# A change to a kernel

A Trainium2 kernel in Tile. Each change is traced through the code before it is run; then its result is given, and at the end why.

## The reference

~~~python
import numpy as np
import jax
import jax.numpy as jnp
def _softmax(x, axis=-1):
    return jax.nn.softmax(x, axis=axis)
def _gelu(x):
    return jax.nn.gelu(x, approximate=True)
def _silu(x):
    return jax.nn.silu(x)
def _sigmoid(x):
    return jax.nn.sigmoid(x)
def _layernorm(x, axis=-1, eps=1e-5):
    m = jnp.mean(x, axis=axis, keepdims=True)
    v = jnp.var(x, axis=axis, keepdims=True)
    return (x - m) / jnp.sqrt(v + eps)
def _scatter_add(tgt, idx, src, axis=0):
    return tgt.at[idx].add(src)
def _segment_sum(src, seg, n):
    return jax.ops.segment_sum(src, seg, n)
kernel_name = 'mk_adj_resnorm_d2_adj_512_b29884'
def setup_inputs(seed: int = 0):
    np.random.seed(seed)
    _w = jnp.asarray
    def _rec_inputs():
        import jax
        import jax.numpy as jnp
        _gk = jax.random.key(seed)
        x = -0.0005207 + 1.001 * jax.random.normal(jax.random.fold_in(_gk, 1), (4096, 512), jnp.float32)
        _a = jax.random.bernoulli(jax.random.fold_in(_gk, 2), 0.0078125, (4096, 4096))
        _af = _a.astype(jnp.float32)
        adj = _af
        return x, adj
    x, adj = _rec_inputs()
    def _L0_gnn_setup():
        import jax, jax.numpy as jnp
        import numpy as np
        N = 4096
        IN = 512
        D = 128
        H = 4
        SLOPE = 0.2
        NEG = -1e+30
        key = jax.random.key(seed)
        ks = jax.random.split(key, 8)
        stdv = 1.0 / np.sqrt(H * D)
        inputs = jax.random.normal(ks[0], (N, IN), jnp.float32)
        adjacency = jax.random.randint(ks[1], (N, N), 0, 2).astype(jnp.float32)
        weight = jax.random.uniform(ks[2], (IN, H * D), jnp.float32, -stdv, stdv)
        weight_u = jax.random.uniform(ks[3], (H, D, 1), jnp.float32, -1.0, 1.0)
        weight_v = jax.random.uniform(ks[4], (H, D, 1), jnp.float32, -1.0, 1.0)
        bias = jax.random.uniform(ks[5], (1, H * D), jnp.float32, -stdv, stdv)
        proj_w = jax.random.normal(ks[6], (IN, H * D), jnp.float32) * 0.02
        proj_b = jnp.zeros((H * D,), jnp.float32)
        return {'inputs': inputs, 'adjacency': adjacency, 'weight': weight, 'weight_u': weight_u, 'weight_v': weight_v, 'bias': bias, 'proj_w': proj_w, 'proj_b': proj_b}
    _L0_gnn_all = _L0_gnn_setup()
    _L0_gnn_in = {k: v for k, v in _L0_gnn_all.items() if k in ('weight', 'weight_u', 'weight_v', 'bias', 'proj_w', 'proj_b', )}
    del _L0_gnn_all
    def _L1_gnn_setup():
        import jax, jax.numpy as jnp
        import numpy as np
        N = 4096
        INPUT_DIM = 512
        KEY_DIM = 64
        OUT_DIM = 512
        N_HEADS = 8
        IDENTITY_BIAS = 0.01
        MASK_VAL = 1e+16
        def _xavier(key, shape, gain=np.sqrt(2.0)):
            std = gain * np.sqrt(2.0 / (shape[-2] + shape[-1]))
            return jax.random.normal(key, shape, dtype=jnp.float32) * np.float32(std)
        key = jax.random.key(seed)
        kx, ka, kk, kq, kv, ko = jax.random.split(key, 6)
        node_matrix = jax.random.normal(kx, (N, INPUT_DIM), dtype=jnp.float32)
        adjacency_matrix = jax.random.bernoulli(ka, 0.01, (N, N)).astype(jnp.float32)
        Wks = _xavier(kk, (N_HEADS, INPUT_DIM, KEY_DIM))
        Wqs = _xavier(kq, (N_HEADS, INPUT_DIM, KEY_DIM))
        Wvs = _xavier(kv, (N_HEADS, INPUT_DIM, KEY_DIM))
        Wo = _xavier(ko, (N_HEADS, KEY_DIM, OUT_DIM))
        return {'node_matrix': node_matrix, 'adjacency_matrix': adjacency_matrix, 'Wks': Wks, 'Wqs': Wqs, 'Wvs': Wvs, 'Wo': Wo}
    _L1_gnn_all = _L1_gnn_setup()
    _L1_gnn_in = {k: v for k, v in _L1_gnn_all.items() if k in ('Wks', 'Wqs', 'Wvs', 'Wo', )}
    del _L1_gnn_all
    return {
        "x": x,
        "adj": adj,
        "L0_gnn_weight": _L0_gnn_in["weight"],
        "L0_gnn_weight_u": _L0_gnn_in["weight_u"],
        "L0_gnn_weight_v": _L0_gnn_in["weight_v"],
        "L0_gnn_bias": _L0_gnn_in["bias"],
        "L0_gnn_proj_w": _L0_gnn_in["proj_w"],
        "L0_gnn_proj_b": _L0_gnn_in["proj_b"],
        "L1_gnn_Wks": _L1_gnn_in["Wks"],
        "L1_gnn_Wqs": _L1_gnn_in["Wqs"],
        "L1_gnn_Wvs": _L1_gnn_in["Wvs"],
        "L1_gnn_Wo": _L1_gnn_in["Wo"],
    }
def reference(x, adj, L0_gnn_weight, L0_gnn_weight_u, L0_gnn_weight_v, L0_gnn_bias, L0_gnn_proj_w, L0_gnn_proj_b, L1_gnn_Wks, L1_gnn_Wqs, L1_gnn_Wvs, L1_gnn_Wo):
    import jax
    import jax.numpy as jnp
    def _L0_gnn_ref(inputs, adjacency, weight, weight_u, weight_v, bias, proj_w, proj_b):
        import jax, jax.numpy as jnp
        import numpy as np
        N = 4096
        IN = 512
        D = 128
        H = 4
        SLOPE = 0.2
        NEG = -1e+30
        support = (inputs @ weight).reshape(N, H, D).transpose(1, 0, 2)
        f1 = jnp.einsum('hnd,hdo->hn', support, weight_u)[:, None, :]
        f2 = jnp.einsum('hnd,hdo->hn', support, weight_v)[:, :, None]
        logits = f1 + f2
        w = jnp.where(logits >= 0, logits, SLOPE * logits)
        masked = w * adjacency[None]
        mask = masked != 0
        z = jnp.where(mask, masked, NEG)
        attn = jax.nn.softmax(z, axis=-1) * mask
        out = jnp.einsum('hij,hjd->hid', attn, support)
        out = out.transpose(1, 0, 2).reshape(N, H * D)
        out = out + bias
        out = out + inputs @ proj_w + proj_b
        return out
    def _L1_gnn_ref(node_matrix, adjacency_matrix, Wks, Wqs, Wvs, Wo):
        import jax, jax.numpy as jnp
        import numpy as np
        N = 4096
        INPUT_DIM = 512
        KEY_DIM = 64
        OUT_DIM = 512
        N_HEADS = 8
        IDENTITY_BIAS = 0.01
        MASK_VAL = 1e+16
        def _xavier(key, shape, gain=np.sqrt(2.0)):
            std = gain * np.sqrt(2.0 / (shape[-2] + shape[-1]))
            return jax.random.normal(key, shape, dtype=jnp.float32) * np.float32(std)
        n = node_matrix.shape[0]
        kd = Wks.shape[-1]
        eye = jnp.eye(n, dtype=node_matrix.dtype)
        adj = jnp.maximum(adjacency_matrix, eye)
        q = jnp.einsum('nd,hdk->hnk', node_matrix, Wqs)
        k = jnp.einsum('nd,hdk->hnk', node_matrix, Wks)
        v = jnp.einsum('nd,hdk->hnk', node_matrix, Wvs)
        scores = jnp.einsum('hqk,hmk->hqm', q, k) * kd ** (-0.5)
        scores = scores + IDENTITY_BIAS * eye - MASK_VAL * (1.0 - adj)
        att = jax.nn.softmax(scores, axis=-1)
        return jnp.einsum('hqm,hmk,hko->qo', att, v, Wo)
    x = _layernorm(x + _L0_gnn_ref(x, adj, L0_gnn_weight, L0_gnn_weight_u, L0_gnn_weight_v, L0_gnn_bias, L0_gnn_proj_w, L0_gnn_proj_b), axis=-1)
    x = _layernorm(x + _L1_gnn_ref(x, adj, L1_gnn_Wks, L1_gnn_Wqs, L1_gnn_Wvs, L1_gnn_Wo), axis=-1)
    return x
~~~

## The kernel

This version passes the check below. Parts that the changes do not touch are left out, as marked.

~~~python
from contextlib import ExitStack
import concourse.bass as bass
import concourse.tile as tile
from concourse import mybir
from concourse.masks import make_identity
from concourse._compat import with_exitstack
F32 = mybir.dt.float32
BF16 = mybir.dt.bfloat16
I32 = mybir.dt.int32
F8 = mybir.dt.float8e4
AF = mybir.ActivationFunctionType
ALU = mybir.AluOpType
AX = mybir.AxisListType
DRAM = bass.MemoryType.DRAM
PSUM = bass.MemoryType.PSUM
P = 128
# ... lines 17 to 29 left out
    def at(self, steps, fn):
        self.todo.append((self.n + steps, fn))
    def step(self):
        self.n += 1
        due = [fn for n, fn in self.todo if n <= self.n]
        self.todo = [(n, fn) for n, fn in self.todo if n > self.n]
        for fn in due:
            fn()
# ... lines 38 to 57 left out
):
    nc = tc.nc
    N, D = x.shape
    H0, D0, _ = weight_u.shape
    H1, _, KD = wks.shape
    NT = N // P
    NG = NT // 4
    KC = D // P
    PW = 1024
    NP = N // PW
# ... lines 68 to 71 left out
    small = ctx.enter_context(tc.tile_pool(name="gsmall", bufs=3))
# ... lines 73 to 147 left out
                        "sums": small.tile([P, heads, NP], F32, name="sums"),
# ... lines 149 to 167 left out
    with tc.tile_pool(name="l0", bufs=1) as l0:
# ... lines 169 to 171 left out
        with tc.tile_pool(name="l0s", bufs=2) as sp, \
                tc.tile_pool(name="l0sp", bufs=2, space=PSUM) as ps:
# ... lines 174 to 212 left out
                    base = sp.tile([P, D], F32, name="base")
# ... lines 214 to 223 left out
        with tc.tile_pool(name="l0w", bufs=2) as wp, \
                tc.tile_pool(name="l0r", bufs=LA + 2) as ring, \
                tc.tile_pool(name="l0p", bufs=1, space=PSUM) as ps:
# ... lines 227 to 261 left out
    with tc.tile_pool(name="l1", bufs=1) as l1:
# ... lines 263 to 266 left out
        with tc.tile_pool(name="l1s", bufs=2) as sp, \
                tc.tile_pool(name="l1sp", bufs=2, space=PSUM) as ps:
# ... lines 269 to 290 left out
                        nc.tensor.matmul(k_ps, w3["wk"][:, c, m * P:(m + 1) * P], xT[:, c, :],
                                         start=(c == 0), stop=(c == KC - 1))
# ... lines 293 to 295 left out
                        nc.tensor.matmul(q_ps, w3["wq"][:, c, m * P:(m + 1) * P], xT[:, c, :],
                                         start=(c == 0), stop=(c == KC - 1))
# ... lines 298 to 302 left out
                        nc.tensor.matmul(v_ps, xT[:, c, t * P:(t + 1) * P], w3["wv"][:, c, :],
                                         start=(c == 0), stop=(c == KC - 1))
                    nc.scalar.activation(v[:, 4 * g + t, :], v_ps, AF.Copy)
        with tc.tile_pool(name="l1w", bufs=2) as wp, \
                tc.tile_pool(name="l1r", bufs=LA + 2) as ring, \
                tc.tile_pool(name="l1p", bufs=1, space=PSUM) as ps:
# ... lines 309 to 386 left out
):
    nc = tc.nc
    N, D = x.shape
    H0, D0, _ = weight_u.shape
    H1, _, KD = wks.shape
    NT = N // P
    G = 512
    NG = N // G
    GT = G // P
    KC = D // P
# ... lines 397 to 401 left out
    W = 1024
    NW = N // W
    WT = W // P
    CJ = 4
    NCJ = NT // CJ
# ... lines 407 to 409 left out
    SQ = 32
    NQ = P // SQ
    HG = G // 2
# ... lines 413 to 416 left out
    small = main.enter_context(tc.tile_pool(name="small", bufs=6))
# ... lines 418 to 471 left out
    def wait_by_tile(name, bufs, **kw):
        return tc.tile_pool(name=name, bufs=bufs, reuse_waits="tile", **kw)
# ... lines 474 to 476 left out
    xp = right.enter_context(tc.tile_pool(name="xp", bufs=2, space=PSUM, side="right"))
    later = Later()
    order = (1, 5, 2, 6, 7, 3, 4)
    of_weights = {5: ((1, 0), (1, 1), ALU.add), 6: (5, (0, 0), ALU.subtract),
                  7: ((0, 0), (1, 0), ALU.subtract), 3: ((0, 1), 6, ALU.subtract)}
    of_features = {5: ((0, 1), (0, 0), ALU.subtract), 6: ((1, 1), 5, ALU.subtract),
                   7: ((1, 1), (0, 1), ALU.subtract), 4: ((1, 0), 6, ALU.subtract)}
    plain_weights = {1: (0, 0), 2: (0, 1), 4: (1, 1), 7: (1, 0)}
    plain_features = {1: (0, 0), 2: (1, 0), 3: (1, 1)}
    with tc.tile_pool(name="l0", bufs=NG) as l0, \
            tc.tile_pool(name="l0t", bufs=NCJ) as adjT_p, \
            tc.tile_pool(name="l0w", bufs=2) as wp, \
            tc.tile_pool(name="op", bufs=6, space=PSUM) as op:
# ... lines 490 to 518 left out
        def load_fr(w, h):
            fr_t[w, h] = wp.tile([P, 2, W], F32, name="fr_t")
            src = fr_d[w]
# ... lines 522 to 547 left out
        with tc.tile_pool(name="l0s", bufs=2) as sp:
# ... lines 549 to 576 left out
            def factors(g, s4):
# ... lines 578 to 583 left out
                src = fs[g][:, 1].rearrange("p t h -> p h t")
                nc.scalar.activation(fr[:, 0], src, AF.Copy)
                nc.scalar.activation(fr[:, 1], src, AF.Exp, scale=1.0 - SLOPE)
                flat = fs[g].rearrange("p k t h -> p k (t h)")
# ... lines 588 to 592 left out
                for h in range(H0):
                    dst = s4[:, h] if h else s0
# ... lines 595 to 598 left out
                def rest():
# ... lines 600 to 603 left out
                    dst = fr_d[g * G // W][:, :, r0:r0 + G].rearrange(
# ... lines 605 to 611 left out
            beside = {}
# ... lines 613 to 622 left out
            early = {5: lambda: signs(0, 0, 0), 8: lambda: front(0, 0, 0), 9: lambda: front(0, 0, 1),
# ... lines 624 to 639 left out
            def combine_w(engine, kind, which):
# ... lines 641 to 644 left out
                for i in which:
                    dst, a, b = of[i]
# ... lines 647 to 654 left out
            x_s, sb = {}, {}
            def room(tag):
                if tag == "y_sb":
                    return sp.tile([P, G // SQ, P], F32, name="y_sb", bufs=3).rearrange(
# ... lines 659 to 693 left out
            tiles, base = {}, {}
# ... lines 695 to 703 left out
            def product(g, s4, kind, i):
                if i in (1, 5, 6, 7):
                    tiles[kind, i] = op.tile([P, G], F32, name="o_ps")
                out = tiles[kind, {2: 1, 3: 5, 4: 7}.get(i, i)]
                more = i in (2, 3, 4)
# ... lines 709 to 714 left out
                if i == 1:
                    if kind == "b":
                        for n in range(2):
                            base[n] = sp.tile([P, 2, D], F32, name="base", bufs=3)
# ... lines 719 to 725 left out
                u2, p5 = sb[kind, 1], sb[kind, 5]
                last = block_of(kind, s4, 1, 1)
# ... lines 728 to 741 left out
                if kind == "b" and i in (3, 4):
                    n = (3, 4).index(i)
                    engine = nc.vector if g == NG - 1 else nc.gpsimd
# ... lines 745 to 769 left out
            uv_ps = [xp.tile([P, H0, D0], F32, name="x_ps") for _ in range(2)]
            usual = [(kind, i) for i in (1, 5, 2, 6, 7, 3, 4) for kind in ("s", "b")]
            begin = [(kind, i) for kind in ("s", "b") for i in (1, 2, 5, 6, 7, 3, 4)]
            end = [(kind, i) for kind in ("s", "b") for i in (1, 5, 2, 6, 7, 3, 4)]
            for g in range(NG):
                fs[g] = l0.tile([P, 2, GT, H0], F32, name="f")
                s4 = sp.tile([P, H0, GT, W0], F32, name="s4")
                plan = end if g == NG - 1 else usual if g else begin
                todo = {}
                for k, (i, wait, n, m) in enumerate(
                        ((2, 1, 0, 0), (3, 0, 0, 1), (7, 3, 1, 1), (4, 0, 1, 0))):
                    todo.setdefault(plan.index(("s", i)) + wait if g else 7 + k, []).append((n, m))
                for k, (kind, i) in enumerate(plan):
# ... lines 783 to 799 left out
                    first = 0 if g else 10
# ... lines 801 to 813 left out
        turn_p = right.enter_context(wait_by_tile("turn", 2, side="right"))
        wk = turn_p.tile([P, KC, H1, KD], F32, name="wk", bufs=1)
# ... lines 816 to 834 left out
        def block(w, m, c):
            return w.rearrange("p c h k -> p c (h k)")[:, 2 * c:2 * c + 2,
                                                       m * D // 2:(m + 1) * D // 2]
        with wait_by_tile("l0v", 2) as vp:
            pools[1] = vp, vp
            def beside_unit(w, h, j):
# ... lines 841 to 855 left out
                if w + 1 < NW:
                    for c in range(NCJ):
                        first, step = (48, 8) if w else (50, 8)
# ... lines 859 to 873 left out
                elif u == NT + KC * NQ + CJ:
                    nc.vector.tensor_tensor(wk_low, block(wk, 1, 0), block(wk, 1, 1), op=ALU.add)
                elif u >= 2 * NT and u % CJ == 0:
# ... lines 877 to 883 left out
            def finish(w, h, o):
# ... lines 885 to 887 left out
                def invert(k):
                    width = min(BK, WT - k * BK)
                    den = small.tile([P, BK], F32, name="den")
                    nc.vector.tensor_scalar(den[:, 0:width], o[k][:, 0:width, D0], 1e-30, None,
                                            op0=ALU.max)
                    rinv[k] = small.tile([P, BK], F32, name="rinv")
                    nc.vector.reciprocal(rinv[k][:, 0:width], den[:, 0:width])
                def divide(t):
                    k, b = t // BK, t % BK
                    nc.scalar.activation(agg_t[w][:, t, h, :], o[k][:, b, 0:D0], AF.Copy,
                                         scale=rinv[k][:, b:b + 1])
                for k in range(len(o)):
                    later.at(2, lambda k=k: invert(k))
                for t in range(WT):
                    later.at(4 + t, lambda t=t: divide(t))
                    if h == H0 - 1:
                        later.at(5 + t, lambda t=t: add_base(w, t))
                        later.at(10 + 5 * t // 2 if w + 1 < NW else 12 + 2 * t,
                                 lambda t=t: close(w, t))
            def add_base(w, t):
                i = w * WT + t
                nc.gpsimd.dma_start(agg_t[w][:, t].rearrange("p h d -> p (h d)"),
                                    base_d[i // GT][:, i % GT, :], accum_op=ALU.add)
            def close(w, t):
# ... lines 912 to 914 left out
                def normalise():
                    nc.scalar.activation(y, y, AF.Identity, bias=nb, scale=rs)
                    nc.sync.dma_start(x1_d[i // GT][i % GT * P:(i % GT + 1) * P, :], y)
                later.at(5 if w + 1 < NW else 6, normalise)
            for n, (w, h, j) in enumerate(steps):
# ... lines 920 to 922 left out
                if j == 0:
                    o_t[w, h] = [op.tile([P, G], F32, name="o_ps")[:, 0:BK * W0].rearrange(
                        "p (b d) -> p b d", b=BK) for _ in range((WT + BK - 1) // BK)]
                o = o_t[w, h]
                p = p_t.pop((w, h, j))
                s = sup[w * H0 + h, j // GT][:, j % GT, :]
                for t in range(WT):
                    nc.tensor.matmul(o[t // BK][:, t % BK, :], p[:, t * P:(t + 1) * P], s,
                                     start=(j == 0 and t % BK == 0), stop=(j == NT - 1),
                                     skip_group_check=True)
                if j == NT - 1:
                    finish(w, h, o_t.pop((w, h)))
                later.step()
            for _ in range(2 + WT):
                later.step()
    with wait_by_tile("l1", 1) as l1, wait_by_tile("l1a", 2) as lp, \
# ... lines 939 to 941 left out
        kt, vt, qt, at, mdt, pt, pw, q_sum, o_t, o_sb, on_t = ({} for _ in range(11))
        def load_adjT(w, c):
            at[w, c] = lp.tile([P, CJ, W], F8, name="adjT1", bufs=NCJ + 3)
            nc.sync.dma_start(at[w, c], adjT_d[w][c])
        def mask(g, j):
            r = g * G % W
            return at[g * G // W, j // CJ][:, j % CJ, r:r + G]
        def finish_md(g, t):
            if t == 0:
                mdt[g] = lp.tile([P, GT, G], F32, name="md", bufs=1)
            nc.scalar.activation(mdt[g][:, t, :], mask(g, g * GT + t), AF.Copy)
            d = mdt[g][:, t, t * P:(t + 1) * P]
            nc.gpsimd.affine_select(out=d, in_=d, compare_op=ALU.not_equal, base=0,
                                    fill=1.0100501670841679, pattern=[[-1, P]],
                                    channel_multiplier=1)
        def load_kv(g, m, c):
            kt[g, m, c] = lp.tile([P, 2 * G], F32, name="k_sb", bufs=3)
            nc.sync.dma_start(kt[g, m, c], k_d[m][c].rearrange("p a r -> p (a r)"))
            vt[g, m, c] = lp.tile([P, CH, P], F32, name="v_sb", bufs=3)
            nc.sync.dma_start(vt[g, m, c], v_d[m][c])
        def load_q(g, m):
            qt[g, m] = lp.tile([P, G], F32, name="q_sb")
            nc.sync.dma_start(qt[g, m], q_d[m][g])
        def score(g, m, j):
            s = ps.tile([P, HP, G], F32, name="s_ps")
            a = j % CH * P
            k = kt[g, m, j // CH]
            for c in range(0, P, MS):
                for e in range(HP):
                    r = slice(e * KD, (e + 1) * KD)
                    nc.tensor.matmul(s[c:c + MS, e, :], k[r, a + c:a + c + MS],
                                     qt[g, m][r, :], start=True, stop=True)
            return s
        first = {}
        with wait_by_tile("l1s", 2) as sp:
            wq = sp.tile([P, KC, H1, KD], F32, name="wq", bufs=1)
            wv = sp.tile([P, KC, H1, KD], F32, name="wv", bufs=1)
            def load_all(dst, src):
                for c in range(KC):
                    for a in range(NQ):
                        load_w(dst, src, c, a)
            load_all(wq, wqs)
            def spare():
                return lp.tile([P, 2, 2, D // 2], F32, name="adjT1", bufs=NCJ + 3)
            wk_s, wq_s = [spare()], [spare() for _ in range(2)]
            wk_s = {5: wk_low, 6: wk_s[0][:, 0], 3: wk_s[0][:, 1], 7: block(wk, 1, 0)}
# ... lines 988 to 997 stand in the diff
                engine.tensor_tensor(sums[i], a, c, op=op)
# ... lines 999 to 1019 stand in the diff
                            for r in range(2):
                                for c in range(2):
                                    nc.tensor.matmul(
                                        half[:, r, :],
                                        x[:, c, (2 * n + r) * P:(2 * n + r + 1) * P], a[:, c, :],
                                        start=not more and r == 0 and c == 0, stop=c == 1,
                                        skip_group_check=True)
                        else:
                            for c in range(2):
# ... lines 1029 to 1034 stand in the diff
                        nc.scalar.activation(dst[:, k * n:(k + 1) * n], src, AF.Copy)
                def store(c, queue=nc.sync):
                    for n in range(2):
                        m, g = 2 * (int(c[0]) - 1) + n, 2 * pair + int(c[1]) - 1
                        if kind == "v":
                            queue.dma_start(
                                v_d[m][g // 2][:, g % 2 * GT:(g % 2 + 1) * GT, :],
                                out[c].rearrange("p (t d) -> p t d", t=GT)[
                                    :, :, n * P:(n + 1) * P])
                        else:
                            queue.dma_start(k_d[m][g // 2][:, g % 2, :] if kind == "k"
# ... lines 1046 to 1069 stand in the diff
                    elif i == 5:
                        copy(p5, t[i])
                    elif i == 2:
# ... lines 1073 to 1096 stand in the diff
                def bring(n):
                    load_x1(*halves[n], turn_p if pair % 2 else sp)
                def turn(n):
# ... lines 1100 to 1149 stand in the diff
        right.close()
        with wait_by_tile("l1w", 2) as wp, wait_by_tile("l1o", 1, space=PSUM) as op:
            NB = 3
            later = Later()
            pairs = [(g, m) for g in range(NG) for m in range(NP1)]
            units = [(g, m, j) for g, m in pairs for j in range(NT)]
            index = {u: n for n, u in enumerate(units)}
            diagonal = {index[g - 1, NP1 - 1, 0] + (g + 1) * GT + t: (g, t)
                        for g in range(1, NG) for t in range(GT)}
            def loads(u):
                n = index[u]
                g, m, j = u
                if j % CH == 0:
                    if n + CH < len(units):
                        g1, m1, j1 = units[n + CH]
                        if j1 == 0:
                            load_q(g1, m1)
                        if (g1, m1, j1 // CH) not in kt:
                            load_kv(g1, m1, j1 // CH)
                if m == NP1 - 1 and (g + 1) * G % W == 0 and g + 1 < NG and j % CJ == 0:
                    for c in ((0, 1) if j == 0 else (j // CJ + 1,) if j // CJ + 1 < NCJ else ()):
                        load_adjT((g + 1) * G // W, c)
                if n in diagonal:
                    finish_md(*diagonal[n])
            def scores(g, m, j):
                loads((g, m, j))
                return first[index[g, m, j]] if index[g, m, j] in first else score(g, m, j)
            def weigh(g, m, j, s):
                if index[g, m, j] not in first:
                    nc.scalar.activation(s, s, AF.Exp, scale=float(KD) ** -0.5)
                p = wp.tile([P, HP, G], F32, name="p1", bufs=18)
                keep = mdt[g][:, j % GT, :] if j // GT == g else mask(g, j)
                nc.vector.tensor_tensor(p, s, keep[:, None, :].to_broadcast([P, HP, G]),
                                        op=ALU.mult)
                pt[g, m, j] = pw[g, m, j] = p
            def add_up(g, m, j):
                if j % 2 == 0:
                    return
                a, b = pt.pop((g, m, j - 1)), pt.pop((g, m, j))
                i, n = j // 2, NT // 2
                at_end = (g, m) == pairs[-1]
                def first():
                    q_sum[g, m] = wp.tile([P, HP, G], F32, name="q_sum")
                    nc.gpsimd.tensor_tensor(q_sum[g, m], a, b, op=ALU.add)
                def add(p):
                    q = q_sum[g, m]
                    nc.gpsimd.tensor_tensor(q, q, p, op=ALU.add)
                if i == 0:
                    later.at(1, first)
                elif at_end and i >= n - 5:
                    last_sum.extend((a, b))
                elif i % 8 == 7:
                    later.at(2, lambda: add(a))
                    later.at(3, lambda: add(b))
                else:
                    later.at(2, lambda: nc.gpsimd.dma_start(a, b, accum_op=ALU.add))
                    later.at(5, lambda: add(a))
            last_sum = []
            def products(g, m, j):
# ... lines 1209 to 1211 left out
                p = pw.pop((g, m, j))
                v = vt[g, m, j // CH]
                for n in range(2):
                    r = slice(n * MS, (n + 1) * MS)
                    for e in range(HP):
                        c = slice(e * KD, (e + 1) * KD)
                        nc.tensor.matmul(o[c, n, :], v[r, j % CH, c], p[r, e, :],
                                         start=(j == 0), stop=(j == NT - 1))
            def all_sums(qs, s):
                for n, q in enumerate(qs):
                    for c in range(0, P, MA):
                        nc.tensor.matmul(s[c:c + MA, :], ones[:, 0:MA], q[:, c // KD, :],
                                         start=(n == 0), stop=(n == len(qs) - 1))
            GH = G // 2
            def places():
                return [(c, c // KD, slice(c // MA % 2 * GH, (c // MA % 2 + 1) * GH))
# ... lines 1228 to 1232 left out
            def divide(g, m, s):
                if m == 0:
                    on_t[g] = wp.tile([P, NP1, G], F32, name="on")
                n = index[g, m, 0] // NT
                den = wp.tile([P, GH], F32, name="den_h", bufs=1)
                nc.scalar.activation(den, s[:, 0:GH], AF.Copy, accum_out=total[:, n:n + 1])
                rh = wp.tile([P, GH], F32, name="r_h", bufs=1)
                r = wp.tile([P, G], F32, name="r1", bufs=1)
                def spread(c, e, half):
                    for a in range(e * KD, (e + 1) * KD, MA):
                        nc.scalar.activation(r[a:a + MA, half], rh[c:c + MA, :], AF.Copy)
                def rest():
                    nc.scalar.activation(den, rh, AF.Copy, accum_out=most[:, n:n + 1])
                    nc.gpsimd.tensor_tensor(on_t[g][:, m, :], o_sb.pop((g, m)), r, op=ALU.mult)
# ... lines 1247 to 1249 left out
                for t in range(GH // P):
                    later.at(1 + t, lambda t=t: invert(t))
                for k, place in enumerate(places()):
                    later.at(3 + k // 2, lambda place=place: spread(*place))
                later.at(6, rest)
            def divide_at_once(g, m, s):
                n = index[g, m, 0] // NT
                r = wp.tile([P, G], F32, name="r1", bufs=1)
                o = o_sb.pop((g, m))
# ... lines 1259 to 1272 left out
            def close1(g, t, s, wait=4):
# ... lines 1274 to 1280 left out
                later.at(wait, normalise)
# ... lines 1282 to 1286 left out
            last, y_t = [], {}
            def step(batch, extra_sum, extra_tile, wait=4):
                got = [scores(*u) for u in batch]
                if extra_tile and extra_tile not in y_t:
                    load_y(*extra_tile)
                if extra_sum or extra_tile:
                    extra = ps.tile([P, HP, G], F32, name="s_ps")
                if extra_sum:
                    half_sums(q_sum.pop(extra_sum), extra[:, 0, :])
                if extra_tile:
                    project(*extra_tile, extra[:, 1, :])
                for u, su in zip(batch, got):
                    weigh(*u, su)
                if extra_tile:
                    close1(*extra_tile, extra[:, 1, :], wait)
                if extra_sum:
                    divide(*extra_sum, extra[:, 0, :])
                for u in batch:
                    add_up(*u)
                for g, m, j in last:
                    products(g, m, j)
                for g, m, j in last:
                    if j == NT - 1:
                        o_sb[g, m] = wp.tile([P, G], F32, name="o_sb")
                        o = o_t.pop((g, m))
                        nc.scalar.activation(o_sb[g, m], o[:, 0, :], AF.Copy)
                        nc.vector.tensor_tensor(o_sb[g, m], o_sb[g, m], o[:, 1, :], op=ALU.add)
                last[:] = batch
                later.step()
            for n, (g, m) in enumerate(pairs):
                for js in per_pair if n + 1 < len(pairs) else last_pair:
                    whole = len(js) == NB
# ... lines 1319 to 1359 left out
def kernel(**inputs):
# ... lines 1361 to 1366 left out
    arrays, args = {}, []
    for name in _INS:
        a = _np.ascontiguousarray(inputs[name])
        arrays[f"in_{name}_dram"] = a
        args.append(nc.dram_tensor(f"in_{name}_dram", a.shape, _mybir.dt.from_np(a.dtype), kind="ExternalInput").ap())
    for i, (shape, dtype) in enumerate(_OUTS):
        dt = _mybir.dt.from_np(_np.dtype(dtype))
        args.append(nc.dram_tensor(f"out_{i}_dram", shape, dt, kind="ExternalOutput").ap())
# ... lines 1375 to 1379 left out
~~~

## The check

Each version is built for the chip and then run in the instruction-level simulator with its race detector on. The run must end, and the outputs must be finite and agree with the reference within bounds. A version can fail by a data race, a semaphore race, a deadlock, NaN or inf, wrong values, a read of memory that it has not written, or a refusal by the build. The simulator fills memory that was never written with NaN and refuses most reads of bytes that still belong to an earlier tile. Tile gives a tile its slot at its first write; tiles of one tag take their slots in the order in which the code first writes them, while other ready work may be reordered; a deadlock over slots is found when the kernel is built.

## Change 1, to the kernel above

~~~diff
--- before.py
+++ after.py
@@ -988,10 +988,48 @@
             wq_s = {5: wq_s[0][:, 0], 6: wq_s[0][:, 1], 3: wq_s[1][:, 0], 7: block(wq, 1, 0)}
             wv_s = {i: sp.tile([P, 2, D // 2], F32, name=f"wv_s{i}", bufs=1) for i in (5, 6, 3)}
             wv_s[7] = block(wv, 1, 0)
-            x_s = {i: spare().rearrange("p a b r -> p (a b r)").rearrange(
-                "p (c r) -> p c r", c=2) for i in of_features}
+            deep = (1, 5, 6, 7)
+            def flat():
+                return spare().rearrange("p a b r -> p (a b r)")
+            x_s, x2_s = {}, {}
+            for i in (1, 5, 6, 7, 4):
+                if i in deep:
+                    x2_s[i] = flat().rearrange("p (i r) -> p i r", i=4)
+                if i in (5, 6, 4):
+                    x_s[i] = flat().rearrange("p (c r) -> p c r", c=2)
+            abs_ = flat().rearrange("p (i r) -> p i r", i=2)
+            w2_s = {n: sp.tile([P, len(deep), 3, P], F32, name=f"w2_s{n}", bufs=1)
+                    for n in ("k", "q", "v")}
             def features(pair, c, n):
                 return xTs[2 * pair + n][:, 2 * c:2 * c + 2, :]
+            def of_x(pair, i):
+                if i in plain_features:
+                    return features(pair, *plain_features[i])
+                return features(pair, 0, 1) if i == 7 else x_s[i]
+            def of_w(w, sums, i):
+                return block(w, *plain_weights[i]) if i in plain_weights else sums[i]
+            def of_w2(kind, w, sums, i, k):
+                if k in plain_weights or k == 7:
+                    m, c = plain_weights.get(k, (1, 0))
+                    return of_w(w, sums, i)[:, c, m * P:(m + 1) * P]
+                return w2_s[kind][:, deep.index(i), (5, 6, 3).index(k), :]
+            def of_x2(pair, i, k):
+                if k in plain_features:
+                    c, n = plain_features[k]
+                    return of_x(pair, i)[:, c, n * HG:(n + 1) * HG]
+                return x2_s[i][:, (5, 6, 7, 4).index(k), :]
+            def combine_weights2(engine, kind, w, sums, i):
+                for k in (5, 6, 7, 3):
+                    a, c, op = of_weights[k]
+                    a, c = (of_w2(kind, w, sums, i, n) if isinstance(n, int) else
+                            of_w(w, sums, i)[:, n[1], n[0] * P:(n[0] + 1) * P] for n in (a, c))
+                    engine.tensor_tensor(of_w2(kind, w, sums, i, k), a, c, op=op)
+            def combine_features2(engine, pair, i):
+                for k in (5, 6, 7, 4):
+                    a, c, op = of_features[k]
+                    a, c = (of_x2(pair, i, n) if isinstance(n, int) else
+                            of_x(pair, i)[:, n[0], n[1] * HG:(n[1] + 1) * HG] for n in (a, c))
+                    engine.tensor_tensor(of_x2(pair, i, k), a, c, op=op)
             def combine_weights(engine, w, sums, i):
                 a, c, op = of_weights[i]
                 a, c = (sums[k] if isinstance(k, int) else block(w, *k) for k in (a, c))
@@ -999,21 +1037,23 @@
             def combine_features(engine, pair, i):
                 a, c, op = of_features[i]
                 a, c = (x_s[k] if isinstance(k, int) else features(pair, *k) for k in (a, c))
-                engine.tensor_tensor(x_s[i], a, c, op=op)
+                engine.tensor_tensor(of_x(pair, i), a, c, op=op)
             def take_out(name):
                 return lp.tile([P, 2 * G], F32, name=name, bufs=3)
-            def gemm(w, sums, kind, pair, beside):
+            def gemm(w, sums, kind, pair, beside, deep=()):
                 last = kind == "v" and pair == NG // 2 - 1
                 out = {}
                 for n, c in enumerate(("11", "22", "12", "21")):
                     out[c] = take_out("k_sb" if n % 2 else "v_sb")
-                u2, p5 = (sp.tile([P, 2 * G], F32, name=n, bufs=2) for n in ("u2", "p5"))
+                u2, p5 = (sp.tile([P, 2 * G], F32, name=n, bufs=1) for n in ("u2", "p5"))
                 def new():
                     return [ps.tile([P, HP, G], F32, name="s_ps").rearrange("p e r -> p (e r)")]
-                def product(i, t, more=False):
-                    a = block(w, *plain_weights[i]) if i in plain_weights else sums[i]
-                    x = features(pair, *plain_features[i]) if i in plain_features else x_s[i]
-                    for n in range(2):
+                def spread():
+                    return [xp.tile([P, GT, P], F32, name="x_ps").rearrange("p t r -> p (t r)")
+                            for _ in range(2)]
+                def product(i, t, more=False, ns=range(2)):
+                    a, x = of_w(w, sums, i), of_x(pair, i)
+                    for n in ns:
                         half = t[0][:, n * G:(n + 1) * G] if len(t) == 1 else t[n]
                         if kind == "v":
                             half = half.rearrange("p (t d) -> p t d", t=2)
@@ -1029,6 +1069,15 @@
                                 nc.tensor.matmul(half, a[:, c, n * P:(n + 1) * P], x[:, c, :],
                                                  start=not more and c == 0, stop=c == 1,
                                                  skip_group_check=True)
+                def small(i, k, dst, start):
+                    a, x = of_w2(kind, w, sums, i, k), of_x2(pair, i, k)
+                    if kind == "v":
+                        for r in range(2):
+                            nc.tensor.matmul(dst[:, r * P:(r + 1) * P], x[:, r * P:(r + 1) * P], a,
+                                             start=start and r == 0, stop=True,
+                                             skip_group_check=True)
+                    else:
+                        nc.tensor.matmul(dst, a, x, start=start, stop=True, skip_group_check=True)
                 def copy(dst, t):
                     n = 2 * G // len(t)
                     for k, src in enumerate(t):
@@ -1046,24 +1095,70 @@
                                               else q_d[m][g], out[c][:, n * G:(n + 1) * G])
                 def pool(dst, a, c, op):
                     nc.gpsimd.tensor_tensor(dst, a, c, op=op)
-                def add(dst, t):
+                def add(dst, t, base):
                     n = 2 * G // len(t)
                     for k, src in enumerate(t):
                         part = slice(k * n, (k + 1) * n)
-                        nc.vector.tensor_tensor(dst[:, part], src, u2[:, part], op=ALU.add)
-                t = {}
-                for i in order:
-                    if i == (7 if last else 1 if kind == "k" and pair == 0 else 0):
-                        t[i] = [xp.tile([P, GT, P], F32, name="x_ps").rearrange(
-                            "p t r -> p (t r)") for _ in range(2)]
-                    elif i in (1, 5, 6, 7):
-                        t[i] = new()
+                        nc.vector.tensor_tensor(dst[:, part], src, base[:, part], op=ALU.add)
+                def shape(a):
+                    return a.rearrange("p (t d) -> p t d", t=2) if kind == "v" else a
+                def part(a, n, r):
+                    if kind == "v":
+                        return a.rearrange("p (t d) -> p t d", t=GT)[:, 2 * r:2 * r + 2,
+                                                                    n * P:(n + 1) * P]
+                    return a[:, n * G + r * HG:n * G + (r + 1) * HG]
+                def sum_(dst, a, c):
+                    nc.vector.tensor_tensor(dst, a, c, op=ALU.add)
+                held = {}
+                def begin(i, dst, base):
+                    t = new()[0]
+                    q = [t[:, k * HG:(k + 1) * HG] for k in range(4)]
+                    for k, at, start in ((1, 0, True), (5, 1, False), (6, 3, True), (7, 2, False)):
+                        small(i, k, q[at], start)
+                    ab = abs_[:, (1, 5, 6, 7).index(i) % 2]
+                    nc.scalar.activation(ab, t[:, 0:G], AF.Copy)
+                    v2, p5s = ab[:, 0:HG], ab[:, HG:G]
+                    if base is None:
+                        sum_(v2, q[3], v2)
+                        sum_(part(dst, 1, 1), shape(q[2]), shape(v2))
+                    else:
+                        sum_(q[3], q[3], v2)
+                        if kind == "v":
+                            both, b = (a.rearrange("p (r t d) -> p r t d", r=2, t=2)[:, :, :, P:]
+                                       for a in (dst, base))
+                            sum_(both, b, shape(q[3])[:, None].to_broadcast([P, 2, 2, P]))
+                            sum_(part(dst, 0, 1), shape(q[3]), part(base, 0, 1))
+                        else:
+                            both, b = (a[:, HG:].rearrange("p (k r) -> p k r", k=3)
+                                       for a in (dst, base))
+                            sum_(both, b, q[3][:, None].to_broadcast([P, 3, HG]))
+                        sum_(part(dst, 1, 1), shape(q[2]), part(dst, 1, 1))
+                    pool(part(dst, 1, 1), part(dst, 1, 1), shape(p5s), ALU.add)
+                    held[i] = t, q, v2, dst, base
+                def end(i):
+                    t, q, v2, dst, base = held.pop(i)
+                    for k, at in ((2, 0), (3, 1), (4, 2)):
+                        small(i, k, q[at], False)
+                    if base is None:
+                        nc.scalar.activation(part(dst, 0, 0), shape(q[0]), AF.Copy)
+                    else:
+                        sum_(part(dst, 0, 0), shape(q[0]), part(base, 0, 0))
+                    if kind == "v":
+                        for at, n, r in ((1, 0, 1), (2, 1, 0)):
+                            sum_(part(dst, n, r), shape(q[at]),
+                                 shape(v2) if base is None else part(dst, n, r))
+                    else:
+                        src, to = t[:, HG:3 * HG], dst[:, HG:3 * HG]
+                        if base is None:
+                            src, to = (a.rearrange("p (k r) -> p k r", k=2) for a in (src, to))
+                            sum_(to, src, v2[:, None].to_broadcast([P, 2, HG]))
+                        else:
+                            sum_(to, src, to)
+                def whole(i):
+                    if i in (1, 5, 6, 7):
+                        t[i] = spread() if i == 1 and kind == "k" and pair == 0 else new()
                     else:
                         t[i] = t[{2: 1, 3: 5, 4: 7}[i]]
-                    if i == 4 and last:
-                        for n in range(3):
-                            first[n] = score(0, 0, n)
-                            nc.scalar.activation(first[n], first[n], AF.Exp, scale=float(KD) ** -0.5)
                     product(i, t[i], more=i in (2, 3, 4))
                     if i == 1:
                         copy(u2, t[i])
@@ -1073,24 +1168,64 @@
                         copy(out["11"], t[i])
                         store("11")
                     elif i == 6:
-                        add(u2, t[i])
+                        add(u2, t[i], u2)
                     elif i == 7:
-                        add(out["22"], t[i])
+                        add(out["22"], t[i], u2)
                         pool(out["22"], out["22"], p5, ALU.add)
                         later.at(1, lambda: store("22"))
+                    else:
+                        c = "12" if i == 3 else "21"
+                        add(out[c], t[i], u2)
+                        store(c)
+                def halved(i, phase):
+                    if phase == 0:
+                        begin(i, {1: u2, 5: p5, 6: u2, 7: out["21"]}[i], u2 if i in (6, 7) else None)
+                        return
+                    if phase == 1:
+                        end(i)
+                    if i == 6:
+                        pool(out["12"], u2, p5, ALU.add)
+                    elif i == 7:
+                        pool(out["22"], out["21"], p5, ALU.add)
+                        later.at(1, lambda: store("22"))
+                    elif i == 2:
+                        t = new()
+                        product(2, t)
+                        add(out["11"], t, u2)
+                        store("11")
                     elif i == 3:
-                        add(out["12"], t[i])
+                        t = new()
+                        product(3, t)
+                        add(out["12"], t, out["12"])
                         store("12")
-                    elif last:
-                        copy(out["21"], t[i])
+                    elif i == 4 and last:
+                        t = spread()
+                        product(4, t, ns=(0,))
+                        for n in range(3):
+                            first[n] = score(0, 0, n)
+                            nc.scalar.activation(first[n], first[n], AF.Exp,
+                                                 scale=float(KD) ** -0.5)
+                        product(4, t, ns=(1,))
+                        copy(u2, t)
                         pool(out["21"], out["21"], u2, ALU.add)
                         store("21", nc.gpsimd)
+                    elif i == 4:
+                        t = new()
+                        product(4, t)
+                        add(out["21"], t, out["21"])
+                        store("21")
+                t = {}
+                plan = ((1, 0), (5, 0), (1, 1), (5, 1), (2, 2), (6, 0), (7, 0), (6, 1), (3, 2),
+                        (7, 1), (4, 2)) if deep else [(i, 2) for i in order]
+                for i, phase in plan:
+                    if deep:
+                        halved(i, phase)
                     else:
-                        add(out["21"], t[i])
-                        store("21")
-                    for fn in beside.get(i, []):
-                        fn()
-                    later.step()
+                        whole(i)
+                    if phase:
+                        for fn in beside.get(i, []):
+                            fn()
+                        later.step()
             for pair in range(NG // 2):
                 more = pair + 1 < NG // 2
                 halves = [(2 * pair + 2 + n // 2, n % 2) for n in range(4)] if more else []
@@ -1100,50 +1235,59 @@
                     for c in range(KC):
                         turn_x1(*halves[n], c)
                 beside = {}
+                def beside_at(n, fn, *args):
+                    beside.setdefault(n, []).append(lambda: fn(*args))
                 if pair == 0:
                     combine_features(nc.vector, 0, 5)
                     for n, i in ((1, 6), (5, 7), (2, 3)):
-                        beside.setdefault(n, []).append(
-                            lambda i=i: combine_weights(nc.vector, wk, wk_s, i))
+                        beside_at(n, combine_weights, nc.vector, wk, wk_s, i)
                     for n, i in ((1, 6), (5, 7), (2, 4)):
-                        beside.setdefault(n, []).append(
-                            lambda i=i: combine_features(nc.vector, 0, i))
+                        beside_at(n, combine_features, nc.vector, 0, i)
                     for i, n in ((5, 7), (6, 7), (7, 3), (3, 4)):
-                        beside.setdefault(n, []).append(
-                            lambda i=i: combine_weights(nc.gpsimd, wq, wq_s, i))
+                        beside_at(n, combine_weights, nc.gpsimd, wq, wq_s, i)
+                    beside_at(4, load_all, wv, wvs)
+                elif pair == 1:
+                    for n, i in ((1, 1), (5, 5), (2, 6), (3, 7)):
+                        beside_at(n, combine_weights2, nc.vector, "q", wq, wq_s, i)
                 if more:
                     for k, n in ((5, 0), (7, 1)):
-                        beside.setdefault(k, []).append(lambda n=n: bring(n))
-                if pair == 0:
-                    beside.setdefault(4, []).append(lambda: load_all(wv, wvs))
-                gemm(wk, wk_s, "k", pair, beside)
+                        beside_at(k, bring, n)
+                gemm(wk, wk_s, "k", pair, beside, deep if pair else ())
                 beside = {}
                 if pair == 0:
                     for i, n in ((5, 5), (6, 2), (7, 6), (3, 7)):
-                        beside.setdefault(n, []).append(
-                            lambda i=i: combine_weights(nc.gpsimd, wv, wv_s, i))
+                        beside_at(n, combine_weights, nc.gpsimd, wv, wv_s, i)
+                    for n, i in ((2, 1), (6, 5), (7, 6), (3, 7)):
+                        beside_at(n, combine_weights2, nc.vector, "k", wk, wk_s, i)
+                    for n, i in ((1, 1), (5, 5), (2, 6), (6, 7)):
+                        beside_at(n, combine_features2, nc.gpsimd, 0, i)
+                    for n, i in ((3, 5), (3, 1), (4, 6), (4, 7)):
+                        beside_at(n, combine_weights2, nc.gpsimd, "v", wv, wv_s, i)
                 if more:
                     for k, fn, n in ((1, turn, 0), (5, turn, 1), (5, bring, 2), (6, bring, 3),
                                      (4, turn, 2)):
-                        beside.setdefault(k, []).append(lambda fn=fn, n=n: fn(n))
+                        beside_at(k, fn, n)
                 else:
-                    for c in range(3):
-                        load_adjT(0, c)
+                    load_adjT(0, 0)
                     load_q(0, 0)
-                gemm(wq, wq_s, "q", pair, beside)
+                gemm(wq, wq_s, "q", pair, beside, deep if pair else ())
                 beside = {}
                 if more:
-                    beside[1] = [lambda: turn(3)]
-                    for i, n in ((5, 5), (6, 6), (7, 7), (4, 4)):
-                        beside.setdefault(n, []).append(
-                            lambda i=i: combine_features(nc.vector, pair + 1, i))
+                    beside_at(1, turn, 3)
+                    for i, n in ((5, 5), (6, 6), (7, 2), (4, 4)):
+                        beside_at(n, combine_features, nc.vector, pair + 1, i)
+                    for i, n in ((1, 5), (5, 2), (6, 3), (7, 7)):
+                        beside_at(n, combine_features2, nc.gpsimd, pair + 1, i)
                 else:
-                    beside[5] = [lambda: load_kv(0, 0, 0)]
-                    beside[2] = [lambda: [load_adjT(0, c) for c in range(3, NCJ - 2)],
-                                 lambda: [finish_md(0, t) for t in range(GT)]]
-                    beside[7] = [lambda: load_kv(0, 0, 1),
-                                 lambda: [load_adjT(0, c) for c in range(NCJ - 2, NCJ)]]
-                gemm(wv, wv_s, "v", pair, beside)
+                    beside_at(5, load_kv, 0, 0, 0)
+                    for c in range(1, 4):
+                        beside_at(5, load_adjT, 0, c)
+                    for t in range(GT):
+                        beside_at(6, finish_md, 0, t)
+                    beside_at(4, load_kv, 0, 0, 1)
+                    for c in range(4, NCJ):
+                        beside_at(7, load_adjT, 0, c)
+                gemm(wv, wv_s, "v", pair, beside, deep)
                 xTs.pop(2 * pair)
                 xTs.pop(2 * pair + 1)
             later.flush()
~~~

### Trace

1. The diff, in order.
- Sums: `x_s` loses entry 7. `x2_s` (4 tiles), `x_s` (3) and `abs_` (1) come from tag `adjT1`, and `w2_s` is new in `sp`. New inner-level helpers appear; `of_x(pair, 7)` is now `features(pair, 0, 1)`, written in place.
- `gemm`: gains `deep`; `u2` and `p5` drop to one buffer; `spread` uses `x_ps`; `small` does inner products into quarters `q` of an `s_ps` tile.
- `begin`/`end`, `whole`/`halved` and the `plan` of phases are new.
- Driver: new `beside_at` placements for inner sums, `load_adjT`, `finish_md` and `load_kv`.

2. Slots of `adjT1`. NCJ = 32/4 = 8, so there are 11 slots. Spares: 1 (`wk_s`) + 2 (`wq_s`) + 4 + 3 + 1 = 11. `load_adjT(0, 0)` comes after the last k gemm, the last user of the `wk_s` tile. In the last v gemm, loads 1 to 3 come after `end(5)`: the two `wq_s` tiles, `x2_s[1]`, `x2_s[5]` and `x_s[5]` are done. Loads 4 to 7 follow `end(7)`: `x2_s[6]`, `x_s[6]`, `x2_s[7]` and `abs_` are done too. Ten released slots cover eight tiles, so no cycle.

3. In-place features. `combine_features(…, 7)` overwrites feature block (0,1). Are the old values wanted later? `of_features[5]` reads (0,1) earlier, and `plain_features` is (0,0), (1,0), (1,1). This closes.

4. In-place weights. `of_w2(…, k=7)` overwrites inner block (1,0) of outer operands 1, 5, 6, 7. Outer 6 reads outer 5 and (0,0), and outer 3 reads outer 6. For v: outer 6 is formed beside 2, outer 3 beside 7, inner 5 and 1 beside 3, inner 6 and 7 beside 4. The order is 1, 5, 2, 6, 7, 3, 4, so each read precedes the overwrite. For k, the inner sums start in q of pair 0, when outer sums are complete. For q they run in k of pair 1, after all `wq_s`. All are written before first use.

5. Features for the next pair in the v gemm: `x_s[5]` is rewritten after `end(5)`, `x2_s[1]` beside 5 after `end(1)`, `x2_s[5]` beside 2, `x2_s[6]` beside 3, `x2_s[7]` beside 7 after `end(7)`. The old readers come first each time.

6. PSUM bits. q[0], q[1] lie in one bank, q[2], q[3] in the next. `(1, 0, True), (5, 1, False)` clears bank 0 once; `(6, 3, True), (7, 2, False)` clears bank 1 once. `end` adds with `start` False into q[0], q[1], q[2], whose bits are set. The Trainium skill's PSUM page says that a flagless matmul overwrites where the bit is clear and adds where it is set, so the sums hold. VectorE writes only q[3], which no later matmul touches. Each `tensor_tensor` has at most one PSUM input, and the GpSimd adds are SBUF only.

7. Inner algebra, one product alone. `begin` copies p1 and p5 to `ab` and forms u = p1+p6. With a base it writes base+u to parts (0,1), (1,0), (1,1), then adds p7 and p5 to (1,1). `end` makes (0,0) = base + p1+p2, adds p5+p3 to (0,1) and p7+p4 to (1,0). A single product is right if its base is final at `begin` for the last three parts, and at `end` for (0,0).

8. Outer order. The plan is `(1, 0), (5, 0), (1, 1), (5, 1), (2, 2), (6, 0), (7, 0), (6, 1), (3, 2), (7, 1), (4, 2)`. Is the base final at each `begin`?
- (6,0): base `u2` = product 1, finished by `end(1)`. Final. `out["11"]` has already read it at (2,2).
- (7,0): `begin(7, out["21"], u2)`. Now `u2` holds, in (0,1) and (1,0), product 1 plus u of product 6 only. Those partial values go into `out["21"]` by `sum_(both, b, q[3]…)`.
- (6,1): `end(6)` executes `sum_(to, src, to)` on `u2[:, HG:3 * HG]`, adding p5+p3 and p7+p4 of product 6 after that read. For v, the loop over `part(dst, n, r)` does the same.
- (7,1): `end(7)` executes `sum_(to, src, to)` on `out["21"]`, adding only product 7's own quarters. It rereads `base` only for (0,0).

9. Is the missing term restored elsewhere? `out["12"]` is pooled from `u2` after `end(6)` and is right. `out["22"]` is pooled from `out["21"]`, and `out["21"]` gets only `product(4, t)` afterwards. Nothing adds to them what `end(6)` put into `u2`. Parts (0,1) and (1,0) of blocks 21 and 22 therefore lack product 6's inner terms, in every deep gemm: k and q from pair 1, v from pair 0. Tile orders these accesses as traced, so this is deterministic and not a race.

10. Size of the error. The weight deviation is sqrt(2)·sqrt(2/576) = 0.083, and normalised x has variance 1, so a right k or q has deviation about sqrt(512)·0.083 = 1.9. Product 6 combines three blocks on each side. Inner p5 combines two of those on each side, giving 128·6·6 = 4608 variance units, and p3 gives 128·12·3 = 4608. Their sum, 9216 against 512, is a ratio of 18, so the missing term has deviation about 8.

11. Effect on scores. Blocks 21 and 22 store to `m` = 2, 3. For g ≥ 2, wrong q columns meet wrong k columns of the same heads. The score deviation is about 8·8·sqrt(64)/8 = 64. `nc.scalar.activation(s, s, AF.Exp, scale=float(KD) ** -0.5)` subtracts no maximum, and fp32 exp overflows above about 88.7. That is 1.4 deviations, so many entries become inf. `tensor_tensor(p, s, keep…, op=ALU.mult)` multiplies by a mask that is mostly 0, and inf·0 is NaN. It enters the products and the sums.

12. The remaining moves. In the last v gemm, `load_kv(0, 0, 0)` beside 5 precedes `score(0, 0, n)`, and `load_q(0, 0)` precedes the q gemm; both read pair 0's results. The scores take three `s_ps` tiles while product 4 sits in `x_ps`. `finish_md(0, t)` reads `at[0, 0]`, loaded earlier. `load_kv(0, 0, 1)` comes after block 22's delayed store and block 21's. The `ps` and `sp` totals rest on omitted lines: `w2_s` adds 18432 bytes and `u2`/`p5` give back 8192, so no total can be formed.

13. Weighing. The certain fault is `begin(7)` reading `u2` before `end(6)` completes it. Its values are finite when stored, but the unshifted exponential turns them into inf and then NaN before any output comparison. Plain wrong values are the second possibility, if the scores were smaller than estimated. A space refusal cannot be excluded but has no printed support. The forecast is NaN or inf.

Verdict before the run: it produces NaN or inf (chance of passing: 4 in 100).

### Result

The version produced NaN or inf.

~~~text
NonfiniteError: dt.float32@s_ps_14651_set:[[1024, 128], [1, 1024]]_acted has 1 nonfinite elements, 0.000762939453125%
~~~

## Trying a fix

Steps 8 and 9 found it: `begin(7)` runs before `end(6)`. The nonfinite `_acted` element in `s_ps_14651` is an `s_ps` tile after an activation, matching step 11's `AF.Exp` overflow. `[1024, 128], [1, 1024]` holds 131072 elements, so 0.000762939453125% is one. `(6, 1)` must precede `(7, 0)`.

~~~diff
--- before.py
+++ after.py
@@ -1216,5 +1216,5 @@
                         store("21")
                 t = {}
-                plan = ((1, 0), (5, 0), (1, 1), (5, 1), (2, 2), (6, 0), (7, 0), (6, 1), (3, 2),
+                plan = ((1, 0), (5, 0), (1, 1), (5, 1), (2, 2), (6, 0), (6, 1), (7, 0), (3, 2),
                         (7, 1), (4, 2)) if deep else [(i, 2) for i in order]
                 for i, phase in plan:
~~~

With `(6, 1)` first, `u2` holds all of products 1 and 6 when `begin(7)` takes it as base, so blocks 21 and 22 are complete. Product 6's tile is finished before product 7's begins, so no more `s_ps` tiles are live. The halves of `abs_`, the `beside` order and the space stay the same. The risk left is a second fault in the new sums or a left-out line, hidden by the overflow; a pass is likely. Chance of passing: 86 in 100.

The patched version passed the check.

The run confirms that completing product 6 before `begin(7)` is enough: the outputs are finite and within bounds. It measures neither the size of the missing term nor which scores overflowed, and the patched version was not run on a chip. The patch cures the fault and keeps both levels of products. It gives up having product 7's first phase between the two phases of product 6. The code shows no second place: products 1 and 5 begin without a base, and product 6 begins after `end(1)` has completed its base.

## Why change 1 failed

The deciding rule is the algebra in the code: each part of a base must be complete when it is copied, unless what is missing is added to the copy as well. Tile orders the accesses as the program writes them, so it keeps a wrong program order too. Before the change, `add(u2, t[i])` at product 6 added the whole product to `u2` before product 7 was formed, so no partial base existed. The wrong arithmetic is in the program itself, so a chip would compute wrong values too (not run).

The trace in hindsight. Right cause, at steps 8 and 9, which follow `u2` through `begin(7, out["21"], u2)` and `end(6)`; the passing run bears them out.

Step 11 is incomplete: it considers only g ≥ 2, while the right queries of g = 0 and m = 2 meet wrong keys first, with a score deviation of about 1.9·8·8/8, or 15. A single nonfinite element in a tile suits that better than 64; that it is such a tile is likely, not stated. The run was stopped at the activation, before the mask product that step 11 also names. Step 12's doubt about space rested on left-out lines; the build reached simulation, which settles it.

To carry over. When a recursive product is split into begin and end phases and interleaved, check for each phase that copies a base whether every phase still adding to that base comes earlier or, where one comes later, whether its addition reaches the copy too.
